# A change to a kernel

A Trainium2 kernel in raw Bass. Each change is traced through the code before it is run; then its result is given, and at the end why.

## The inputs

The reference program's inputs, by name, type and shape:

~~~text
x: float32 [6250, 128]
src: int32 [100000]
dst: int32 [100000]
edge_attr_16: float32 [100000, 16]
L0_gnn_Wq: float32 [128, 128]
L0_gnn_Wk: float32 [128, 128]
L0_gnn_Wv: float32 [128, 128]
L0_gnn_W0: float32 [128, 128]
L0_gnn_ln1_g: float32 [128]
L0_gnn_ln1_b: float32 [128]
L0_gnn_fc1_w: float32 [128, 512]
L0_gnn_fc1_b: float32 [512]
L0_gnn_fc2_w: float32 [512, 128]
L0_gnn_fc2_b: float32 [128]
L0_gnn_ln2_g: float32 [128]
L0_gnn_ln2_b: float32 [128]
L1_gnn_req_emb: float32 [1, 16]
L1_gnn_W1f: float32 [160, 128]
L1_gnn_b1f: float32 [128]
L1_gnn_W2f: float32 [128, 128]
L1_gnn_b2f: float32 [128]
L1_gnn_W1b: float32 [160, 128]
L1_gnn_b1b: float32 [128]
L1_gnn_W2b: float32 [128, 128]
L1_gnn_b2b: float32 [128]
L1_gnn_Wu: float32 [128, 128]
L1_gnn_bu: float32 [128]
L1_gnn_eps: float32 [1]
~~~

## The kernel

This version passes the check below. Parts that the changes do not touch are left out, as marked.

~~~python
from contextlib import ExitStack
import concourse.bass as bass
from concourse import mybir
F32 = mybir.dt.float32
BF16 = mybir.dt.bfloat16
I32 = mybir.dt.int32
ALU = mybir.AluOpType
ACT = mybir.ActivationFunctionType
AX_X = mybir.AxisListType.X
ds = bass.ds
P = 128
N = 6250
D = 128
E = 100000
H = 8
DH = D // H
FF = 512
FC = FF // P
# ... lines 19 to 22 left out
NT = 125
TILES = N // NT
GRP = 5
GROUPS = TILES // GRP
assert TILES * NT == N and GROUPS * GRP == TILES
AW = DH + 1
RW = H * AW
QKV = 3 * D
W = P
G = 14
# ... lines 33 to 54 left out
EG = 7
KE = EG * EA
KR = KE - EA
EN = EG * D
NE = G // EG
# ... lines 60 to 63 left out
def gnn_kernel(nc, x, src, dst, ea, wq, wk, wv, w0, ln1g, ln1b, fc1w, fc1b, fc2w, fc2b, ln2g, ln2b,
               req, w1f, b1f, w2f, b2f, w1b, b1b, w2b, b2b, wu, bu, eps, out):
    with ExitStack() as ctx:
        def dram(name, shape, dt):
            return nc.dram_tensor(name, shape, dt, kind="Internal").ap()
        def sb(name, shape, dt=F32):
            return ctx.enter_context(nc.sbuf_tensor(name, shape, dt))
        def sem(name):
            return ctx.enter_context(nc.semaphore(name))
# ... lines 73 to 83 left out
        xs = sb("xs", [P, TILES * D])
        nodes = sb("nodes", [P, NW])
        ident = sb("ident", [P, P])
        iota_row = sb("iota_row", [P, P])
        iota_col = sb("iota_col", [P, 1])
        ones = sb("ones", [P, P])
        w0_sb = sb("w0_sb", [P, D])
# ... lines 91 to 96 stand in the diff
        w2u = sb("w2u", [P, 3 * D])
        b2col = sb("b2col", [P, 2])
        bucol = sb("bucol", [P, 1])
        dbu = sb("dbu", [2, D])
        epsc = sb("epsc", [P, 1])
        eps_ln = sb("eps_ln", [P, 1])
        tab_sb = [sb(f"tab_sb{l}", [1, 5 * TE], I32) for l in range(2)]
        iters_sb = sb("iters_sb", [1, 4], I32)
        nj = [sb(f"nj{l}", [P, TE]) for l in range(2)]
        njc = sb("njc", [P, TE])
        ucol = sb("ucol", [P, TE])
        way_sb = sb("way_sb", [P, 2 * TE])
        eaT = sb("eaT", [KE + 1, 2 * NE * P])
        mark = sb("mark", [P, 4])
        ARENA = 32864
        arena = sb("arena", [P, ARENA])
# ... lines 113 to 153 left out
        w2wu = carve(4 * D)
# ... lines 155 to 176 left out
        nTa = carve(GRP * NT, 0)
        nTh = carve(GRP * P)
        res = carve(GRP * D)
        h1 = carve(GRP * D)
        h1c = carve(2 * GRP * D)
        ffT = carve(FC * GRP * P)
        norm1 = [carve(n) for n in (GRP * 6, GRP * 2, GRP, GRP, GRP)]
        norm2 = [carve(n) for n in (GRP * 6, GRP * 2, GRP, GRP, GRP)]
        nTx = carve(GRP * P)
        res2 = carve(GRP * D)
# ... lines 187 to 201 left out
        ps = ctx.enter_context(nc.psum_tensor("ps", [P, 8 * 512], F32))
        def bank(b, n=1):
            return ps[:, b * 512:(b + n) * 512]
        s_const = sem("s_const"); s_pool = sem("s_pool")
        s_w = sem("s_w"); s_w2 = sem("s_w2"); s_w3 = sem("s_w3"); s_w4 = sem("s_w4"); s_blk = sem("s_blk"); s_dst = sem("s_dst")
        s_x = [sem(f"s_x{k}") for k in range(GROUPS // 2)]
        s_xr = sem("s_xr")
        s_wmm = sem("s_wmm"); s_wcp = sem("s_wcp")
        s_xTp = sem("s_xTp"); s_xT = sem("s_xT"); s_kv = sem("s_kv")
        s_ca = sem("s_ca"); s_cv = sem("s_cv"); s_kvo = [sem(f"s_kvo{k}") for k in range(5)]
        s_pre = sem("s_pre"); s_d0 = sem("s_d0"); s_arr = sem("s_arr"); s_ea = sem("s_ea"); s_eac = sem("s_eac")
# ... lines 213 to 219 stand in the diff
        l_db = sem("l_db")
        l_qw = [sem(f"l_qw{k}") for k in range(2)]
        l_g = [[sem(f"l_g{u}_{k}") for k in range(NP_)] for u in range(RING)]
        l_hot = sem("l_hot"); l_sq = sem("l_sq"); l_hT = sem("l_hT"); l_q = sem("l_q"); l_prod = sem("l_prod")
        l_dif = sem("l_dif"); l_penl = sem("l_penl"); l_dcr = sem("l_dcr"); l_paq = sem("l_paq"); l_paqc = sem("l_paqc")
        l_ml = sem("l_ml"); l_lr = sem("l_lr"); l_xy = sem("l_xy"); l_cd = sem("l_cd"); l_d = sem("l_d"); l_e = sem("l_e")
        l_pva = sem("l_pva"); l_pvb = sem("l_pvb"); l_agg = sem("l_agg"); l_cur = sem("l_cur"); l_av = sem("l_av")
        l_ra = sem("l_ra"); l_avT = sem("l_avT"); l_over = sem("l_over")
        n_aT = sem("n_aT"); n_z = sem("n_z"); n_emb = sem("n_emb")
# ... lines 229 to 236 stand in the diff
        m_pool = sem("m_pool"); m_buf = sem("m_buf")
        m_ld = [sem(f"m_ld{k}") for k in range(RING)]
        m_at = [sem(f"m_at{k}") for k in range(RING)]
# ... lines 240 to 248 left out
        src_halves = src.rearrange("(h p c) -> p h c", h=2, c=EQ)
        v3 = lambda a, b: a.rearrange("p (b c) -> p b c", b=b)
# ... lines 251 to 254 left out
        by_tile = lambda i: nodes[:, 0:N].rearrange("f (p t) -> f t p", t=TILES)[:, ds(i * GRP, GRP), :]
        def bases(eng, *pairs):
            for s_, lag in pairs:
                eng.sem_inc(s_, BASE - lag)
        def counter(eng, name, start):
            c = eng.alloc_register(name)
            eng.reg_mov(c, start)
            return c
        def passes3(eng, one_pass):
# ... lines 264 to 271 stand in the diff
        def passes4(eng, one_pass, n, depth=3):
            for c in range(RING):
                one_pass(c, *(c - k if c >= k else None for k in range(depth + 1)))
            with eng.Fori(0, n) as i:
                for c in range(RING):
                    one_pass(c, *(i * RING + (c + RING - k) for k in range(depth + 1)))
            for c in range(depth):
                one_pass(c, *(n * RING + (c + RING - k) if k > c else None for k in range(depth + 1)))
        def linker(eng, s_):
            made = eng.alloc_register("made")
            eng.reg_mov(made, 0)
            def link(ins, apart=False):
                ins.then_inc(s_, 1)
                eng.reg_add(made, made, 1)
                if apart:
                    eng.wait_ge(s_, 1)
                eng.wait_ge(s_, made)
            return link
        @block.sync
        def _(sp):
            for k, w in enumerate((wk, wv, wq)):
# ... lines 293 to 295 left out
            for k in range(GROUPS // 2):
                sp.dma_start(v3(xs[:, :], TILES)[0:NT, k * span:(k + 1) * span, :], x_rows[:, k * span:(k + 1) * span, :]).then_inc(s_x[k], 16)
                if k == 0:
                    sp.dma_start(v3(xs[:, :], TILES)[NT:P, :, :], x_rows[0:P - NT, :, :]).then_inc(s_xr, 16)
            kvst_s = kvst.rearrange("p (u t d) -> p u t d", u=KVR, t=GRP)
            def store_rows(i):
# ... lines 302 to 304 left out
                sp.dma_start(by_row(kvq_tab, i * GRP, GRP)[:, :, 0:QKV], kvst_s[0:NT, u, :, :]).then_inc(s_kvo[u], 16)
# ... lines 306 to 314 left out
            def load_line(chunk):
                off = entry0(chunk, 0, NB * CH)
                sp.dma_start(dstb, d0[ds(off, DB)].rearrange("(a n) -> a n", a=1).to_broadcast([P, DB])).then_inc(l_db, 16)
# ... lines 318 to 337 left out
            def sp_edges(r, new, a_, b_, c_, e_):
# ... lines 339 to 357 left out
                if type(new) is int:
# ... lines 359 to 365 left out
            def late_loads(c):
                if c == 0:
# ... lines 368 to 371 left out
                    sp.dma_start(w0_sb[:, :], w0).then_inc(s_w4, 16)
                    sp.dma_start(fc1_sb[:, :], fc1w).then_inc(s_w4, 16)
                    sp.dma_start(fc2_sb[:, :, :], fc2w.rearrange("(c p) d -> p c d", p=P)).then_inc(s_w4, 16)
                if c == 1:
                    sp.wait_ge(s_tabo[1], 48)
                    sp.dma_start(tab_sb[1][:, :], tabs[1].rearrange("(a e) f -> a (e f)", a=1)).then_inc(s_tabi[1], 16)
                    sp.dma_start(nj[1][:, :], negs[1].rearrange("(a e) -> a e", a=1).to_broadcast([P, TE])).then_inc(s_tabi[1], 16)
                    sp.dma_start(way_sb[:, :], ways.rearrange("(a e) f -> a (e f)", a=1).to_broadcast([P, 2 * TE])).then_inc(s_tabi[1], 16)
# ... lines 380 to 385 stand in the diff
                    sp.dma_start(bucol[:, :], bu.rearrange("(p a) -> p a", a=1)).then_inc(s_w4, 16)
                    for h in range(2):
                        sp.dma_start(ea1[h * BASE1:h * BASE1 + HALF, :].rearrange("(p c) f -> p (c f)", p=EP),
                                     ea[h * HALF:(h + 1) * HALF, :].rearrange("(p c) f -> p (c f)", p=EP)).then_inc(s_eac, 16)
                if c in (2, 3):
                    w = (w1f, w1b)[c - 2]
                    sp.wait_ge(s_blk, 3)
                    for t in range(EG - 1):
                        sp.dma_start(w1blk[t * EA:(t + 1) * EA, (c - 2) * EN + t * D:(c - 2) * EN + (t + 1) * D],
                                     w[D:D + EA, :]).then_inc(s_w4, 16)
            for k in range(KVR):
                sp.wait_ge(s_kvo[k], 32)
            sp.sem_inc(s_init, 1)
# ... lines 399 to 406 left out
            for r in range(RING):
                sp.wait_ge(s_init, 3)
                sp.wait_ge(l_ix[r], all_i)
                sp.wait_ge(l_ld[r], all_d if r < 2 else all_f)
            sp.wait_ge(s_init, 3)
# ... lines 412 to 427 left out
            with sp.Fori(0, GROUPS) as i:
                sp.wait_ge(n_ys, i + 2)
                sp.dma_start(y_tab.rearrange("(p t w) d -> p t (w d)", t=TILES, w=2)[:, ds(i * GRP, GRP), :],
                             v3(yst[:, ds((i % 2) * (GRP * 2 * D), GRP * 2 * D)], GRP)[0:NT, :, :]).then_inc(n_yo, 16)
# ... lines 432 to 459 left out
            sp.wait_ge(n_yo, 16 * GROUPS)
# ... lines 461 to 467 left out
        def _(pool):
            g = nc.gpsimd
            g.memset(ident[:, :], 0.0).then_inc(s_const, 1)
# ... lines 471 to 484 left out
            def store_rows(i):
                pool.wait_ge(s_ca, acts(i * GRP + GRP - 1))
                pool.wait_ge(s_cv, vecs(i * GRP + GRP - 1))
                pool.dma_start(by_row(kvq_tab, i * GRP, GRP)[:, :, 0:QKV], kvst_s[0:NT, slots[i][0], :, :]).then_inc(s_kvo[slots[i][0]], 16)
# ... lines 489 to 491 left out
            spread = lambda l: pool.dma_start(first[:, 0:NB], firsts[l].rearrange("(a b) -> a b", a=1).to_broadcast([P, NB])).then_inc(s_first[l], 16)
# ... lines 493 to 512 left out
            for k, w in enumerate((w2f, w2b, wu)):
                pool.dma_start(w2wu[:, k * D:(k + 1) * D], w).then_inc(s_w2, 16)
            pool.dma_start(epsc[:, :], row(eps).to_broadcast([P, 1])).then_inc(s_w2, 16)
# ... lines 516 to 533 left out
            g.memset(penl, -BIG).then_inc(s_init, 1)
# ... lines 535 to 544 left out
            pool.dma_start(nj[0][:, :], negs[0].rearrange("(a e) -> a e", a=1).to_broadcast([P, TE])).then_inc(s_tabi[0], 16)
# ... lines 546 to 553 left out
            pool.sem_inc(s_init, 1)
            pool.wait_ge(s_init, 3)
# ... lines 556 to 561 left out
            def gather_chunk(r):
                pool.wait_ge(s_init, 3)
                pool.wait_ge(l_ix[r], landed)
                pool.wait_ge(l_pvb, slot_free)
                for k, (s0, n) in enumerate(PIECES):
                    if k:
                        pool.wait_ge(s_init, 3)
# ... lines 569 to 580 left out
            for r in range(RING):
                gather_chunk(r)
            with pool.Fori(0, n0):
                pool.reg_add(landed, landed, 16)
# ... lines 585 to 602 stand in the diff
            pool.wait_ge(m_buf, 4)
            pool.reg_mov(slot_free, BASE - RING + 1)
            pool.reg_mov(landed, 16)
            pool.wait_ge(s_tabi[1], 48)
            n1 = pool.value_load(iters_sb[0:1, 1:2], min_val=1, max_val=ITERS1)
            yg_s = yg.rearrange("p (u g d) -> p u g d", u=RING, g=G)
            def gather_edges(r):
# ... lines 610 to 612 left out
                for k, (s0, n) in enumerate(PIECES):
# ... lines 614 to 622 left out
            with pool.Fori(0, n1):
# ... lines 624 to 626 left out
        def _(act):
# ... lines 628 to 631 left out
            def act_first(i):
                act.wait_ge(s_xTp, i + 1)
                a.activation(v3(xT, 2)[:, i % 2, :], bank(0, 2)[:, 0:GRP * P], ACT.Copy).then_inc(s_xT, 1)
            act_first(0)
            for i in range(GROUPS):
                if i + 1 < GROUPS:
# ... lines 638 to 640 left out
                for t in range(GRP):
                    j = i * GRP + t
                    if j % 2 == 0:
                        act.wait_ge(s_kv, j + 1)
                        a.activation(kvst_s[0:NT, slots[i][0], t, :], bank(2 + j % 6)[0:NT, 0:QKV], ACT.Copy).then_inc(s_ca, 1)
            def first_loads():
# ... lines 647 to 650 left out
                for c in range(RING):
                    off = act.value_load(tab_sb[0][0:1, ds(5 * c, 1)], min_val=0, max_val=NB * CH)
                    if c == 0:
                        act.dma_start(dstb, d0[ds(off, DB)].rearrange("(a n) -> a n", a=1).to_broadcast([P, DB])).then_inc(l_db, 16)
# ... lines 655 to 660 left out
            a.activation(w2u[:, 0:2 * D], bank(0)[:, 0:2 * D], ACT.Copy).then_inc(s_wcp, 1)
            act.wait_ge(s_wmm, 2)
            a.activation(w1blk[KR:KE + 1, :].rearrange("p (k g d) -> p k g d", k=2, g=EG),
                         bank(1)[KR:KE + 1, 0:2 * D].rearrange("p (k d) -> p k d", k=2)[:, :, None, :].to_broadcast([KE + 1 - KR, 2, EG, D]),
                         ACT.Copy).then_inc(s_wcp, 1)
# ... lines 666 to 669 left out
            a.activation(w2u[:, 0:2 * D], bank(2)[:, 0:2 * D], ACT.Copy).then_inc(s_wcp, 1)
            a.activation(dbu[:, :], bank(3)[0:2, 0:D], ACT.Copy).then_inc(s_wcp, 1)
            act.wait_ge(s_init, 3)
# ... lines 673 to 683 left out
            def lane_masks(chunk, u, r):
                act.wait_ge(l_paq, plus2)
                pq_ = v3(paq, RING)[0:H, r, :]
                a.activation(pq_, pq_, ACT.Copy, scale=-BIG).then_inc(l_paqc, 1)
                line = dstb[:, 1:CH + 1]
                a.activation(line, line, ACT.Square, bias=njc[:, ds(chunk, 1)]).then_inc(l_sq, 1)
# ... lines 690 to 692 left out
                a.activation(ucol[:, ds(chunk, 1)], line[:, CH - 1:CH], ACT.Relu, scale=-1.0, bias=1.0)
                a.activation(hotT.rearrange("n (u g e) -> n u g e", u=2, g=G)[:, u, :, :], line.rearrange("n (e g) -> n g e", g=G),
                             ACT.Relu, scale=-1.0, bias=1.0).then_inc(l_hT, 1)
                act.reg_add(plus2, plus2, 1)
            def asked_from(chunk):
                return not (type(chunk) is int and chunk < 2)
            def penalties(u, r):
                act.wait_ge(l_dif, plus1)
                steps = v3(dif0, 2)[:, u, :]
                a.activation(v3(pen, RING)[:, r, :], steps, ACT.Copy, scale=-BIG)
                a.activation(v3(penl, RING)[:, r, 0:HW].rearrange("p (h g) -> p h g", h=H)[:, :, 1:G],
                             steps[:, None, 1:G].to_broadcast([P, H, G - 1]), ACT.Copy, scale=-BIG).then_inc(l_penl, 1)
                act.reg_add(plus1, plus1, 1)
            def act_edges(r, new, a_, b_, c_, e_):
                u = r % 2
                if b_ is not None:
                    a.activation(v3(dcr, 2)[:, u, :], v3(dcol, RING)[:, (r + 2) % RING, 1:G + 1], ACT.Identity,
                                 bias=nj[0][:, ds(b_, 1)]).then_inc(l_dcr, 1)
                if c_ is not None:
                    a.activation(uc[:, 1 - u:2 - u], ucol[:, ds(c_, 1)], ACT.Copy)
                    act.wait_ge(l_agg, minus3)
                    a.activation(v3(cur, 2)[:, 1 - u, :], bank(5)[:, 0:RW], ACT.Copy).then_inc(l_cur, 1)
                if e_ is not None:
                    base = act.value_load(tab_sb[0][0:1, ds(5 * e_ + 1, 1)], min_val=0, max_val=N)
                    act.wait_ge(l_ra, minus4)
                    a.activation(nodes[:, ds(base, W)], bank(7)[:, 0:W], ACT.Copy).then_inc(l_avT, 1)
# ... lines 719 to 732 left out
            for c in range(2):
                lane_masks(c, c, c)
            act.reg_mov(asked, BASE + NP_)
# ... lines 736 to 759 stand in the diff
                    act.wait_ge(n_y, out_ + 1)
                    act.wait_ge(n_yfree, out_ + 1)
                    y_ = yst[:, ds((out_ % 2) * (GRP * 2 * D), GRP * 2 * D)]
                    a.activation(y_[:, 0:(GRP - 1) * 2 * D], bank(2, 2)[:, 0:(GRP - 1) * 2 * D], ACT.Copy)
                    a.activation(y_[:, (GRP - 1) * 2 * D:GRP * 2 * D], bank(1)[:, D:3 * D], ACT.Copy).then_inc(n_ys, 1)
                if mid is not None:
                    for c in range(FC):
                        relu(mid, c)
                if old is not None:
# ... lines 769 to 783 stand in the diff
            act.wait_ge(m_buf, 4)
            act.wait_ge(s_tabi[1], 48)
            n1 = act.value_load(iters_sb[0:1, 1:2], min_val=1, max_val=ITERS1)
# ... lines 787 to 795 left out
            def act_rows(chunk, r, before):
# ... lines 797 to 799 left out
                a.activation(dcr1, v3(dcol1, RING)[:, r, :], ACT.Identity, bias=nj[1][:, ds(chunk, 1)]).then_inc(m_dcr, 1)
                a.activation(v3(sel, 2)[:, u, :], way_sb[:, ds(chunk * 2, 2)], ACT.Copy).then_inc(m_sel, 1)
            def act_attr(u, made_):
                act.wait_ge(m_eTp, made_)
                a.activation(v3(eaT, 2)[0:KE, u, :], bank(4)[0:KE, 0:NE * P], ACT.Copy).then_inc(m_eT, 1)
# ... lines 805 to 809 left out
            def act_msgs(r, new, a_, b_, c_):
# ... lines 811 to 821 left out
                if b_ is not None:
# ... lines 823 to 825 left out
                    a.activation(outT, bank(4)[:, NE * P:NE * P + W], ACT.Relu, bias=bucol[:, :]).then_inc(f_r, 1)
                if c_ is not None:
                    act.wait_ge(f_var, older)
                    a.activation(norm3[2], norm3[1][:, 1:2], ACT.Sqrt, bias=eps_ln[:, :]).then_inc(f_sd, 1)
# ... lines 830 to 836 left out
            passes4(act, act_msgs, n1)
        @block.tensor
        def _(pe):
# ... lines 840 to 847 stand in the diff
                    pe.wait_ge(s_xT, i)
                for t in range(GRP):
                    j = i * GRP + t
                    last = tp(bank(0, 2)[:, t * P:t * P + NT], xs[0:NT, j * D:(j + 1) * D], ident[0:NT, 0:NT])
                last.then_inc(s_xTp, 1)
            pe_first(0)
            for i in range(GROUPS):
                if i + 1 < GROUPS:
                    pe_first(i + 1)
                pe.wait_ge(s_xT, i + 1)
                for t in range(GRP):
# ... lines 859 to 861 left out
                    mm(bank(2 + j % 6)[0:NT, 0:QKV], v3(xT, 2)[:, i % 2, t * P:t * P + NT], wqkv[:, :]).then_inc(s_kv, 1)
# ... lines 863 to 866 left out
            for k in range(2):
                last = tp(bank(0)[:, k * D:(k + 1) * D], w2wu[:, k * D:(k + 1) * D], ident[:, :])
            last.then_inc(s_wmm, 1)
            for k in range(2):
                mm(bank(1)[0:KE + 1, k * D:(k + 1) * D], reql[:, :], w1r[:, k * D:(k + 1) * D], start=True, stop=False)
                last = mm(bank(1)[0:KE + 1, k * D:(k + 1) * D], reql_one[:, :], b1row[:, k * D:(k + 1) * D], start=False, stop=True)
            last.then_inc(s_wmm, 1)
            pe.wait_ge(s_wcp, 1)
            for k in range(2):
                mm(bank(2)[:, k * D:(k + 1) * D], w2u[:, k * D:(k + 1) * D], w2wu[:, 2 * D:3 * D])
            mm(bank(3)[0:2, 0:D], b2col[:, :], w2wu[:, 2 * D:3 * D]).then_inc(s_wmm, 1)
            pe.wait_ge(s_init, 3)
# ... lines 879 to 893 left out
            def queries(u, k, again):
                s0, n = PIECES[k]
                if k == 0:
                    pe.wait_ge(s_init, 3)
# ... lines 898 to 902 left out
                for t in range(n):
                    last = mm(bank(k)[:, t * D:(t + 1) * D], hotT_s[:, u, s0 + t, :], v3(qwin, 2)[:, u, :])
                last.then_inc(l_q, 1)
# ... lines 906 to 909 left out
            def pe_edges(r, new, a_, b_, c_, e_):
# ... lines 911 to 913 left out
                if a_ is not None:
                    ends = ml_s[:, (r + 3) % RING, :, :]
                    pe.wait_ge(l_ml, minus1)
                    tp(left_right[0:H, 0:P], ends[:, :, G - 1], ident[:, :])
                    tp(left_right[0:H, P:2 * P], ends[:, :, 0], ident[:, :]).then_inc(l_lr, 1)
                if b_ is not None:
# ... lines 920 to 923 left out
                    for t in range(G):
                        if t == PVA:
                            pe.wait_ge(l_pvb, minus2)
                        last = mm(sums, hot_s[:, u, t, :], contrib_s[:, u, t * RW:(t + 1) * RW], start=(t == 0), stop=(t == G - 1))
                    last.then_inc(l_agg, 1)
# ... lines 929 to 931 left out
                if a_ is not None:
                    pe.wait_ge(s_init, 3)
# ... lines 934 to 936 left out
                    tp(carried[:, 0:H], xb[0:H, 0:P], ident[0:H, 0:H])
                    tp(carried[:, H:2 * H], yb[0:H, 1:P + 1], ident[0:H, 0:H]).then_inc(l_cd, 1)
                if c_ is not None:
# ... lines 940 to 942 left out
                    tp(turned[:, 0:W], av, ident[:, :])
                    mm(turned[0:1, W:W + RW], uc[:, w:w + 1], cur_s[:, w, :]).then_inc(l_ra, 1)
# ... lines 945 to 948 left out
                    pe.reg_add(c, c, 1)
            for k in range(NP_):
                queries(0, k, False)
# ... lines 952 to 961 stand in the diff
                    last = mm(bank(4 + 2 * (c % 2), 2)[:, a0:a1], fc1_sb[:, c * P:(c + 1) * P], nTh[:, a0:a1])
                last.then_inc(n_f1, 1)
# ... lines 964 to 1001 stand in the diff
                            last = mm(bank(2, 2)[:, t * D:(t + 1) * D], v3(ffT, FC)[:, c, t * P:(t + 1) * P], fc2_sb[:, c, :],
# ... lines 1003 to 1014 stand in the diff
            mm(bank(7)[0:1, 0:1], ones[:, 0:1], ones[:, 0:1]).then_inc(m_buf, 1)
            pe.wait_ge(m_buf, 4)
            pe.wait_ge(s_w3, 32)
# ... lines 1018 to 1031 left out
            def attr_T(r):
                pe.wait_ge(m_at[r], landed_)
                for k in range(NE):
                    last = tp(bank(4)[0:KE, k * P:(k + 1) * P], eat_s[:, r, k * KE:(k + 1) * KE], ident[:, :])
                last.then_inc(m_eTp, 1)
            def attr(u, j, way):
                s0, n = PIECES[j]
                k, a0 = divmod(s0, EG)
                mm(bank(j)[:, 0:n * D], eaT_s[:, u, k * P:(k + 1) * P], w1blk[:, ds(way + a0 * D, n * D)]).then_inc(m_u, 1)
            def pe_msgs(r, new, a_, b_, c_):
                u = r % 2
                w = 1 - u
                if new is not None:
# ... lines 1045 to 1047 left out
                    mm(bank(6 + u)[0:2, W:2 * W], v3(sel, 2)[:, u, :], v3(hsum, 2)[:, u, :])
                    for k, (s0, n) in enumerate(PIECES):
                        pe.wait_ge(m_con, piece_)
                        for t in range(s0, s0 + n):
                            last = mm(bank(6 + u)[:, 0:W], yg_s[:, r, t, :], hot1_s[:, u, t, :], start=(t == 0), stop=(t == G - 1))
                        if k == NP_ - 1:
                            last.then_inc(m_agg, 1)
# ... lines 1055 to 1058 left out
                if a_ is not None:
# ... lines 1060 to 1063 left out
                    to = bank(4)[:, NE * P:NE * P + W]
                    mm(to, w2u[:, 0:D], acc1[:, ds(base, W)], start=True, stop=False)
                    mm(to, w2u[:, D:2 * D], acc1[:, ds(base + NW, W)], start=False, stop=False)
                    mm(to, w2u[:, 2 * D:3 * D], nodes[:, ds(base, W)], start=False, stop=False)
                    mm(to, dbu[:, :], deg[0:2, ds(base, W)], start=False, stop=True).then_inc(f_o, 1)
                if b_ is not None:
# ... lines 1070 to 1072 left out
                    tp(bank(5)[:, 0:D], outT, ident[:, :]).then_inc(f_tp, 1)
# ... lines 1074 to 1087 left out
            attr_T(2)
            passes4(pe, pe_msgs, n1)
        @block.vector
        def _(dve):
# ... lines 1092 to 1098 stand in the diff
            v.memset(reql[:, :], 0.0).then_inc(s_blk, 1)
            v.memset(b2col[:, :], 0.0).then_inc(s_blk, 1)
            dve.wait_ge(s_dst, 32)
            v.tensor_copy(dstf[0:EP], dsti[0:EP]).then_inc(s_pre, 1)
            ts(v3(srcb, 2)[0:EP, 0, :], v3(srci, 2)[0:EP, 0, :], 2.0, None, ALU.mult)
            ts(v3(srcb, 2)[0:EP, 1, :], v3(srci, 2)[0:EP, 1, :], 2.0, 1.0, ALU.mult, ALU.add).then_inc(s_pre, 1)
            dve.wait_ge(s_pre, 2)
            ts(srci[0:EP], srci[0:EP], 3.0, None, ALU.mult).then_inc(s_pre, 1)
# ... lines 1107 to 1109 left out
            def chunk_table(l):
# ... lines 1111 to 1114 left out
                link(tt(nch[:, 0:nv], first[:, 1:nv + 1], first[:, 0:nv], ALU.subtract))
                link(ts(nch[:, 0:nv], nch[:, 0:nv], 1.0 / W, -0.5 * (W - 1) / W, ALU.mult, ALU.add))
                v.tensor_copy(spos[:, 0:nv], first[:, 0:nv])
                link(ts(nch[:, 0:nv], nch[:, 0:nv], MAGIC, None, ALU.add))
                link(ts(nch[:, 0:nv], nch[:, 0:nv], -MAGIC, 1.0, ALU.add, ALU.add))
                link(v.tensor_tensor_scan(cum[:, 0:nv], ones[:, 0:nv], nch[:, 0:nv], 0.0, op0=ALU.mult, op1=ALU.add))
                step = float(W)
                link(tt(nch[:, 0:nv], cum[:, 0:nv], nch[:, 0:nv], ALU.subtract))
                link(ts(nch[:, 0:nv], nch[:, 0:nv], -step, None, ALU.mult))
                link(tt(spos[:, 0:nv], spos[:, 0:nv], nch[:, 0:nv], ALU.add))
                link(ts(col[0:1, 0:1], cum[0:1, nv - 1:nv], -float(RING), None, ALU.add))
                link(ts(hotv[0:1, 0:64], iota_r[0:1, :], col[0:1, 0:1], 0.0, ALU.is_lt, ALU.add, accum_out=col[0:1, 1:2]))
# ... lines 1127 to 1130 left out
                link(ts(hotv[0:rows_, 0:nv], cum[0:rows_, 0:nv], k, 0.0, ALU.is_le, ALU.add, accum_out=which))
                link(ts(hotv[0:rows_, 0:nv], iota_row[0:rows_, 0:nv], which, None, ALU.is_equal))
                link(tt(hotv[0:rows_, 0:nv], hotv[0:rows_, 0:nv], spos[0:rows_, 0:nv], ALU.mult))
                link(v.tensor_reduce(off, hotv[0:rows_, 0:nv], AX_X, ALU.add))
                link(ts(tile, k, step, None, ALU.mult))
                link(tt(off, off, tile, ALU.add))
                end = (N, N - 1)[l]
                link(ts(below, which, float(nv), float(2 * E), ALU.is_ge, ALU.mult))
                link(tt(off, off, below, ALU.add))
                link(ts(off, off, float(end), None, ALU.min))
                entry = tbe[0:rows_, 0:5].bitcast(I32)
                if l:
                    link(ts(way, which, float(BLK), None, ALU.is_ge))
                    ts(entry[:, 0:1], which, float(CH), None, ALU.mult)
                    ts(entry[:, 1:2], off, float(N - W), None, ALU.min)
                    v.scalar_tensor_tensor(entry[:, 2:3], way, float(NW), off, ALU.mult, ALU.add)
                    v.tensor_copy(entry[:, 4:5], off)
                    ts(entry[:, 3:4], way, float(EN), None, ALU.mult)
                    ts(tbe[0:rows_, 5:6], off, -1.0, None, ALU.mult)
                    ts(tbe[0:rows_, 7:8], way, -1.0, 1.0, ALU.mult, ALU.add)
                    link(v.tensor_copy(tbe[0:rows_, 8:9], way))
                else:
                    ts(entry[:, 0:1], which, float(CH), None, ALU.mult)
                    v.tensor_copy(entry[:, 1:2], off)
                    ts(entry[:, 2:5], tbe[0:rows_, 10:13], 0.0, None, ALU.mult)
                    link(ts(tbe[0:rows_, 5:6], off, -1.0, None, ALU.mult))
# ... lines 1157 to 1161 left out
            for i in range(GROUPS):
                if slots[i][1]:
                    dve.wait_ge(s_kvo[slots[i][0]], 16 * slots[i][1])
                for t in range(GRP):
                    j = i * GRP + t
                    if j % 2:
                        dve.wait_ge(s_kv, j + 1)
                        v.tensor_copy(kvst_s[0:NT, slots[i][0], t, :], bank(2 + j % 6)[0:NT, 0:QKV]).then_inc(s_cv, 1)
# ... lines 1170 to 1173 left out
            v.tensor_copy(columns, iota_row[:, :])
            dve.wait_ge(s_tabi[0], 32)
            ts(njc[:, :], nj[0][:, :], iota_col[:, :], None, ALU.subtract).then_inc(s_njc, 1)
            dve.wait_ge(s_tabo[0], 32)
# ... lines 1178 to 1185 stand in the diff
            minus1 = counter(dve, "dve_minus1", BASE)
            minus2 = counter(dve, "dve_minus2", BASE - 1)
            minus3 = counter(dve, "dve_minus3", BASE - 2)
            minus4 = counter(dve, "dve_minus4", BASE - 3)
# ... lines 1190 to 1201 left out
            def steps(u, r):
                dve.wait_ge(s_init, 3)
                dve.wait_ge(l_ld[r], landed_h)
                tt(v3(dif0, 2)[:, u, :], dcol_s[:, r, 1:DC], dcol_s[:, r, 0:DC - 1], ALU.subtract).then_inc(l_dif, 1)
                if r == RING - 1:
                    dve.reg_add(landed_h, landed_h, 32)
            def lanes(r):
                dve.wait_ge(s_init, 3)
# ... lines 1210 to 1213 left out
                tt(pq_[:, 0, :], more[:, G - 2, :], line[:, 0, :], ALU.subtract)
                tt(pq_[:, 1, :], more[:, G - 1, :], line[:, 1, :], ALU.subtract).then_inc(l_paq, 1)
                dve.reg_add(landed_l, landed_l, 16)
            def scores(r, k):
# ... lines 1218 to 1221 left out
                tt(keys, v3(bank(k)[:, 0:n * D], n), keys, ALU.mult).then_inc(l_prod, 1)
                dve.wait_ge(l_prod, piece_)
                done = v.tensor_reduce(sco_s[:, r, :].rearrange("p (h g) -> p g h", h=H)[:, s0:s0 + n, :],
                                       keys.rearrange("p g (h w) -> p g h w", h=H), AX_X, ALU.add)
                if k == NP_ - 1:
                    link(done)
                dve.reg_add(piece_, piece_, 1)
            def local_max(r):
# ... lines 1230 to 1232 left out
                scan(ml_s[:, r, ::-1], pl[:, HW:0:-1], fl[:, ::-1], -BIG, op0=ALU.add, op1=ALU.max).then_inc(l_ml, 1)
            def across(r):
# ... lines 1235 to 1239 left out
                scan(yb[0:H, 0:P][:, ::-1], qa[:, ::-1], bank(4)[0:H, P:2 * P][:, ::-1], -BIG, op0=ALU.add, op1=ALU.max).then_inc(l_xy, 1)
            def differences(r):
# ... lines 1242 to 1250 left out
                stt(dcar[0:1, :], left[0:1, :], pn[0:1, 0:1], byh(m2)[0:1, :, 0], ALU.add, ALU.subtract).then_inc(l_d, 1)
            def averages(u, r, c_):
                sums = cur_s[:, u, :].rearrange("p (h w) -> p h w", h=H)
                dve.wait_ge(l_cur, minus3)
                if not (type(c_) is int and c_ == 0):
                    dve.wait_ge(l_ra, minus4)
                    dve.wait_ge(l_avT, minus4)
                    link(stt(ctmp[0:1, :].rearrange("p (h w) -> p h w", h=H), bank(7)[0:1, W:W + RW].rearrange("p (h w) -> p h w", h=H),
                             hot_s[0:1, u, 0, 0:1], fac_s[0:1, r, :, None].to_broadcast([1, H, AW]), ALU.mult, ALU.mult))
                    link(tt(cur_s[0:1, u, :], cur_s[0:1, u, :], ctmp[0:1, :], ALU.add))
                link(ts(rden, sums[:, :, DH], 1e-9, None, ALU.add))
                link(v.reciprocal(rden, rden))
                tt(av.rearrange("p (h w) -> p h w", h=H), sums[:, :, 0:DH], rden[:, :, None].to_broadcast([P, H, DH]), ALU.mult).then_inc(l_av, 1)
            def masks(u):
                dve.wait_ge(l_dcr, minus2)
                tt(hot_s[:, u, :, :], columns[:, None, :].to_broadcast([P, G, P]), dcr_s[:, u, :, None].to_broadcast([P, G, P]),
                   ALU.is_equal).then_inc(l_hot, 1)
            def weighted(u, r):
                for s0, s1, done in ((0, PVA, l_pva), (PVA, G, l_pvb)):
                    tt(contrib_s[:, u, s0:s1, :, 0:DH], kv_s[:, r, s0:s1, D:2 * D].rearrange("p g (h w) -> p g h w", h=H),
                       weights.rearrange("p (g h) -> p g h", g=G)[:, s0:s1, :, None].to_broadcast([P, s1 - s0, H, DH]), ALU.mult).then_inc(done, 1)
# ... lines 1272 to 1301 left out
            steps(0, 0)
            for c in range(2):
                lanes(c)
# ... lines 1305 to 1311 stand in the diff
                link(last, apart=True)
                for t in range(GRP):
                    last = v.bn_aggr(norm[1][:, 2 * t:2 * t + 2], norm[0][:, t * 6:(t + 1) * 6])
                last.then_inc(var, 1)
            def normalise(to, t3, norm):
                link(v.reciprocal(norm[3], norm[2]))
                for t in range(GRP):
                    last = ts(to[:, t, :], t3[:, t, :], norm[1][:, 2 * t:2 * t + 1], norm[3][:, t:t + 1], ALU.subtract, ALU.mult)
                return last
# ... lines 1321 to 1333 stand in the diff
                    dve.wait_ge(n_z, old + 1)
                    statistics(q3, n_v[1], norm2)
# ... lines 1336 to 1363 stand in the diff
            n1 = dve.value_load(iters_sb[0:1, 1:2], min_val=1, max_val=ITERS1)
            bases(dve, (m_hot, 0), (m_hid, 0), (m_acc, 0), (f_x, 0), (f_var, 0), (f_out, 0))
            last_ = counter(dve, "dve_last", BASE)
# ... lines 1367 to 1376 left out
            def dve_hot(u, formed):
                dve.wait_ge(m_dcr, formed)
                link(tt(hot1_s[:, u, :, :], columns1[:, None, :].to_broadcast([P, G, W]), dcr1[:, :, None].to_broadcast([P, G, W]),
                        ALU.is_equal))
                v.tensor_reduce(v3(hsum, 2)[:, u, :], hot1_s[:, u, :, :].rearrange("p g n -> p n g"), AX_X, ALU.add).then_inc(m_hot, 1)
            def hidden_rows(u, j):
# ... lines 1383 to 1386 left out
                tt(rows_, v3(bank(j)[:, 0:n * D], n), rows_, ALU.add).then_inc(m_hid, 1)
                dve.reg_add(block_, block_, 1)
            def dve_msgs(r, new, a_, b_, c_):
# ... lines 1390 to 1408 left out
                if a_ is not None:
# ... lines 1410 to 1412 left out
                    tt(degs, degs, bank(6 + w)[0:2, W:2 * W], ALU.add).then_inc(m_acc, 1)
                if new is not None:
                    dve_hot(w, next_)
                if b_ is not None:
                    tt(outT, outT, nodes[:, ds(base, W)], ALU.add).then_inc(f_x, 1)
                if c_ is not None:
# ... lines 1419 to 1421 left out
                    ts(v3(fout, 2)[:, w, :], bank(5)[:, 0:D], norm3[1][:, 0:1], norm3[3], ALU.subtract, ALU.mult).then_inc(f_out, 1)
# ... lines 1423 to 1450 left out
~~~

## The check

Each version is built for the chip and then run in the instruction-level simulator with its race detector on. The run must end, and the outputs must be finite and agree with the reference within bounds. A version can fail by a data race, a semaphore race, a deadlock, NaN or inf, wrong values, a read of memory that it has not written, or a refusal by the build. The simulator fills memory that was never written with NaN and refuses most reads of bytes that still belong to an earlier tile. The race detector takes semaphore waits and drains, with what follows from them, as order. Queue order serves between TensorE's matmuls and transposes, except in the row-tile case below; on another engine it does not order a compute instruction's write after an earlier compute instruction's read, whatever the distance. It also counts as data races, when nothing orders them, two engines on one PSUM bank and 32-partition quadrant, reads included; two matmuls from different row tiles of one tiling mode into one bank and quadrant; and two Pool instructions in which different Q7 cores both read or both write the same 16 partitions, the cores being counted from each operand's start partition. A wait on an engine's compute instruction covers its earlier compute instructions. Most reads of SBUF or PSUM bytes last written under another tensor's name are refused, padding included.

## Change 1, to the kernel above

~~~diff
--- before.py
+++ after.py
@@ -91,6 +91,8 @@
         fc1_sb = sb("fc1_sb", [P, FF])
         fc2_sb = sb("fc2_sb", [P, FC, D])
         fc1b_sb = sb("fc1b_sb", [P, FC])
+        fc1b_all = sb("fc1b_all", [P, FC])
+        ln1_cols = sb("ln1_cols", [P, 2])
         rows = sb("rows", [P, 5, D])
         w1x = sb("w1x", [P, 2 * D])
         w1blk = sb("w1blk", [KE + 1, 2 * EN])
@@ -213,7 +215,7 @@
         s_first = [sem(f"s_first{l}") for l in range(2)]
         s_tab = sem("s_tab"); s_tabo = [sem(f"s_tabo{l}") for l in range(2)]
         s_tabi = [sem(f"s_tabi{l}") for l in range(2)]
-        s_dv = sem("s_dv"); s_wq = sem("s_wq"); s_init = sem("s_init"); s_bank = sem("s_bank"); s_wu = sem("s_wu")
+        s_dv = sem("s_dv"); s_wq = sem("s_wq"); s_init = sem("s_init");
         s_njc = sem("s_njc")
         l_ix = [sem(f"l_ix{k}") for k in range(RING)]
         l_ld = [sem(f"l_ld{k}") for k in range(RING)]
@@ -229,8 +231,8 @@
         n_v = [sem(f"n_v{k}") for k in range(3)]
         n_s = [sem(f"n_s{k}") for k in range(3)]
         n_r = [sem(f"n_r{k}") for k in range(2)]
-        n_n1 = sem("n_n1")
-        n_h1 = sem("n_h1"); n_hTp = sem("n_hTp")
+        n_n1 = sem("n_n1"); n_xb = sem("n_xb"); n_res = sem("n_res")
+        n_b1 = sem("n_b1"); n_b1s = sem("n_b1s"); n_fc1 = sem("n_fc1"); n_hTp = sem("n_hTp")
         n_hT = sem("n_hT"); n_f1 = sem("n_f1"); n_f1s = sem("n_f1s"); n_f2 = sem("n_f2")
         n_h1c = sem("n_h1c"); n_x1 = sem("n_x1"); n_x1c = sem("n_x1c"); n_xTp = sem("n_xTp"); n_xT = sem("n_xT")
         n_y = sem("n_y"); n_ys = sem("n_ys"); n_yo = sem("n_yo"); n_yfree = sem("n_yfree")
@@ -264,8 +266,9 @@
             one_pass(0, None, None, None)
             one_pass(1, 0, None, None)
             one_pass(2, 1, 0, None)
-            with eng.Fori(0, GROUPS - 3) as i:
+            with eng.Fori(0, GROUPS - 4) as i:
                 one_pass(i + 3, i + 2, i + 1, i)
+            one_pass(GROUPS - 1, GROUPS - 2, GROUPS - 3, GROUPS - 4)
             one_pass(None, GROUPS - 1, GROUPS - 2, GROUPS - 3)
             one_pass(None, None, GROUPS - 1, GROUPS - 2)
             one_pass(None, None, None, GROUPS - 1)
@@ -380,6 +383,8 @@
                     for k, t in enumerate((ln1g, ln1b, fc2b, ln2g, ln2b)):
                         sp.dma_start(rows[:, k, :], row(t).to_broadcast([P, D])).then_inc(s_w4, 16)
                     sp.dma_start(fc1b_sb[:, :], fc1b.rearrange("(c p) -> p c", p=P), allow_slow_non_contiguous=True).then_inc(s_w4, 16)
+                    for k, t in enumerate((ln1g, ln1b)):
+                        sp.dma_start(ln1_cols[:, k:k + 1], t.rearrange("(p a) -> p a", a=1)).then_inc(s_w4, 16)
                 if c == 2:
                     for k, w in enumerate((w1f, w1b)):
                         sp.dma_start(w1x[:, k * D:(k + 1) * D], w[0:D, :]).then_inc(s_w4, 16)
@@ -585,18 +590,27 @@
                 for r in range(RING):
                     gather_chunk(r)
             pool.wait_ge(l_over, 4)
-            pool.wait_ge(s_w4, 16 * (12 + 2 * (EG - 1)))
+            pool.wait_ge(s_w4, 16 * (14 + 2 * (EG - 1)))
             def pool_pass(new, mid, old, out_):
                 if new is not None:
-                    pool.wait_ge(n_h1, new + 1)
-                    g.tensor_tensor(v3(h1c[:, ds((new % 2) * (GRP * D), GRP * D)], GRP), v3(h1, GRP),
-                                    rows[:, 2:3, :].to_broadcast([P, GRP, D]), ALU.add).then_inc(n_h1c, 1)
+                    x3 = v3(xs[:, ds(new * (GRP * D), GRP * D)], GRP)
+                    c3 = v3(h1c[:, ds((new % 2) * (GRP * D), GRP * D)], GRP)
+                    pool.wait_ge(n_v[0], new + 1)
+                    g.tensor_tensor(x3, x3, rows[:, 4:5, :].to_broadcast([P, GRP, D]), ALU.add).then_inc(n_xb, 1)
+                    pool.wait_ge(n_n1, new + 1)
+                    g.tensor_tensor(c3, v3(h1, GRP), rows[:, 0:1, :].to_broadcast([P, GRP, D]), ALU.mult).then_inc(n_h1c, 1)
+                    pool.wait_ge(n_h1c, scaled)
+                    pool.reg_add(scaled, scaled, 2)
+                    g.tensor_tensor(c3, c3, rows[:, 1:2, :].to_broadcast([P, GRP, D]), ALU.add).then_inc(n_h1c, 1)
                 if mid is None and old is None and out_ is None:
                     g.memset(acc1, 0.0).then_inc(m_pool, 1)
                     g.memset(deg[0:2, :], 0.0).then_inc(m_pool, 1)
                 if old is not None:
                     pool.wait_ge(n_xT, old + 1)
                     g.tensor_copy(by_tile(old), v3(nTx, GRP)[:, :, 0:NT]).then_inc(n_x1c, 1)
+            g.tensor_tensor(rows[:, 1:2, :], rows[:, 1:2, :], rows[:, 2:3, :], ALU.add).then_inc(m_pool, 1)
+            pool.wait_ge(m_pool, 1)
+            scaled = counter(pool, "scaled", 1)
             pool.sem_inc(n_x1c, 1)
             passes3(pool, pool_pass)
             pool.wait_ge(n_yo, 16 * GROUPS)
@@ -736,24 +750,24 @@
             passes4(act, act_edges, n0, 4)
             a.activation(mark[:, 2:3], eps_ln[:, :], ACT.Copy).then_inc(l_over, 1)
             act.wait_ge(l_over, 4)
-            act.wait_ge(s_w4, 16 * (12 + 2 * (EG - 1)))
+            act.wait_ge(s_w4, 16 * (14 + 2 * (EG - 1)))
             def sqrt(k, at, norm):
                 act.wait_ge(n_v[k], at + 1)
                 a.activation(norm[2], v3(norm[1], GRP)[:, :, 1], ACT.Sqrt, bias=eps_ln[:, :]).then_inc(n_s[k], 1)
             def relu(new, c):
                 act.wait_ge(n_f1, new * FC + (c + 1))
                 a.activation(v3(ffT, FC)[:, c, :], bank(4 + 2 * (c % 2), 2)[:, 0:GRP * P], ACT.Relu,
-                             bias=fc1b_sb[:, c:c + 1]).then_inc(n_f1s, 1)
+                             bias=fc1b_all[:, c:c + 1]).then_inc(n_f1s, 1)
             def normalised(to, t3, norm):
                 for t in range(GRP):
                     last = a.activation(to[:, t, :], t3[:, t, :], ACT.Identity, scale=norm[3][:, t:t + 1], bias=norm[4][:, t:t + 1])
                 return last
             def act_pass(new, mid, old, out_):
-                if new is not None:
+                if type(new) is int and new == 0:
                     a.activation(v3(nTa, GRP), by_tile(new), ACT.Copy).then_inc(n_aT, 1)
                 if mid is not None:
                     act.wait_ge(n_hTp, mid + 1)
-                    a.activation(nTh, bank(0, 2)[:, 0:GRP * P], ACT.Copy).then_inc(n_hT, 1)
+                    a.activation(nTh, bank(6, 2)[:, 0:GRP * P], ACT.Copy).then_inc(n_hT, 1)
                 if old is not None:
                     sqrt(1, old, norm2)
                 if out_ is not None:
@@ -769,15 +783,26 @@
                     sqrt(2, old, norm2)
                     act.wait_ge(n_r[1], old + 1)
                     normalised(v3(res2, GRP), v3(res2, GRP), norm2).then_inc(n_x1, 1)
+                if new is not None and not (type(new) is int and new == GROUPS - 1):
+                    act.wait_ge(n_emb, new + 1)
+                    a.activation(v3(nTa, GRP), by_tile(new + 1), ACT.Copy).then_inc(n_aT, 1)
                 if new is not None:
                     sqrt(0, new, norm1)
-                    act.wait_ge(n_r[0], new + 1)
-                    normalised(v3(res, GRP), v3(res, GRP), norm1).then_inc(n_n1, 1)
                 if old is not None:
                     act.wait_ge(n_xTp, old + 2)
                     act.wait_ge(n_x1c, old + 1)
                     a.activation(nTx, bank(0, 2)[:, 0:GRP * P], ACT.Copy).then_inc(n_xT, 1)
+                if new is not None:
+                    act.wait_ge(n_r[0], new + 1)
+                    if mid is not None:
+                        act.wait_ge(n_hTp, mid + 1)
+                        act.wait_ge(n_h1c, mid * 2 + 2)
+                    normalised(v3(h1, GRP), v3(res, GRP), norm1).then_inc(n_n1, 1)
             act.sem_inc(n_ys, 1)
+            act.wait_ge(n_b1, 1)
+            for c in range(FC):
+                a.activation(fc1b_all[:, c:c + 1], bank(4)[:, c:c + 1], ACT.Identity, bias=fc1b_sb[:, c:c + 1]).then_inc(n_b1s, 1)
+            act.wait_ge(n_b1s, FC)
             passes3(act, act_pass)
             act.wait_ge(n_yo, 16 * GROUPS)
             a.activation(mark[:, 3:4], eps_ln[:, :], ACT.Copy).then_inc(m_buf, 1)
@@ -840,8 +865,7 @@
             mm = nc.tensor.matmul
             tp = nc.tensor.transpose
             pe.wait_ge(s_const, 5)
-            pe.wait_ge(s_bank, 1)
-            pe.wait_ge(s_wq, 1)
+            pe.wait_ge(s_wq, 2)
             def pe_first(i):
                 pe.wait_ge(s_x[i // 2], 16)
                 if i:
@@ -952,10 +976,10 @@
             passes4(pe, pe_edges, n0, 4)
             mm(bank(1)[0:1, 0:1], ones[:, 0:1], ones[:, 0:1]).then_inc(l_over, 1)
             pe.wait_ge(l_over, 4)
-            pe.wait_ge(s_w4, 16 * (12 + 2 * (EG - 1)))
-            def transposes(src, done):
+            pe.wait_ge(s_w4, 16 * (14 + 2 * (EG - 1)))
+            def transposes(to, src, done):
                 for t in range(GRP):
-                    last = tp(bank(0, 2)[:, t * P:(t + 1) * P], src[:, t * D:(t + 1) * D], ident[:, :])
+                    last = tp(to[:, t * P:(t + 1) * P], src[:, t * D:(t + 1) * D], ident[:, :])
                 last.then_inc(done, 1)
             def hidden(mid, c):
                 for a0, a1 in ((0, 512), (512, GRP * P)):
@@ -964,38 +988,43 @@
             def rows_y(t):
                 return bank(2, 2)[:, t * 2 * D:(t + 1) * 2 * D] if t < GRP - 1 else bank(1)[:, D:3 * D]
             def pe_pass(new, mid, old, out_):
-                if mid is not None:
-                    pe.wait_ge(n_h1, mid + 1)
+                if new is not None:
                     if out_ is not None:
                         pe.wait_ge(n_xT, out_ + 1)
-                    transposes(h1, n_hTp)
+                        pe.wait_ge(n_ys, out_ + 1)
+                    if type(new) is int and 0 < new < 3:
+                        pe.wait_ge(n_res, new)
+                    pe.wait_ge(n_aT, new + 1)
+                    for t in range(GRP):
+                        last = mm(bank(0, 2)[0:NT, t * D:(t + 1) * D], nTa[:, t * NT:(t + 1) * NT], w0_sb[:, :])
+                    last.then_inc(n_emb, 1)
+                if mid is not None:
+                    pe.wait_ge(n_n1, mid + 1)
+                    if not (type(mid) is int and mid == 0):
+                        pe.wait_ge(n_f1s, mid * FC)
+                    transposes(bank(6, 2), h1, n_hTp)
                 if old is not None:
                     pe.wait_ge(n_z, old + 1)
                 if out_ is not None:
                     pe.wait_ge(n_xT, out_ + 1)
                     for t in range(GRP):
-                        if t == GRP - 1 and mid is not None:
-                            pe.wait_ge(n_hT, mid + 1)
                         last = mm(rows_y(t), nTx[:, t * P:(t + 1) * P], w1x[:, :])
                     last.then_inc(n_y, 1)
                 if mid is not None:
                     pe.wait_ge(n_hT, mid + 1)
+                    if type(mid) is int and mid == 0:
+                        pe.wait_ge(n_fc1, 1)
+                        pe.wait_ge(n_b1s, FC)
                     hidden(mid, 0)
                     hidden(mid, 1)
-                if out_ is not None:
-                    pe.wait_ge(n_ys, out_ + 2)
-                if new is not None:
-                    pe.wait_ge(n_aT, new + 1)
-                    for t in range(GRP):
-                        last = mm(bank(0, 2)[0:NT, t * D:(t + 1) * D], nTa[:, t * NT:(t + 1) * NT], w0_sb[:, :])
-                    last.then_inc(n_emb, 1)
-                if mid is not None:
                     for c in range(2, FC):
                         pe.wait_ge(n_f1s, mid * FC + (c - 1))
                         hidden(mid, c)
+                    if out_ is not None:
+                        pe.wait_ge(n_ys, out_ + 2)
                     for t in range(GRP):
                         if t == GRP - 2 and old is not None:
-                            turn_rows(new, old)
+                            turn_rows(new, old, out_)
                         for c in range(FC):
                             if t == 0:
                                 pe.wait_ge(n_f1s, mid * FC + (c + 1))
@@ -1003,12 +1032,17 @@
                                       start=(c == 0), stop=(c == FC - 1))
                     last.then_inc(n_f2, 1)
                 elif old is not None:
-                    turn_rows(new, old)
-            def turn_rows(new, old):
-                if new is not None:
-                    pe.wait_ge(n_v[0], new + 1)
+                    turn_rows(new, old, out_)
+            def turn_rows(new, old, out_):
+                if out_ is not None:
+                    pe.wait_ge(n_ys, out_ + 2)
+                if new is not None:
+                    pe.wait_ge(n_res, new + 1)
                 pe.wait_ge(n_x1, old + 1)
-                transposes(res2, n_xTp)
+                transposes(bank(0, 2), res2, n_xTp)
+            for c in range(FC):
+                last = mm(bank(4)[:, c:c + 1], fc1_sb[:, c * P:(c + 1) * P], ln1_cols[:, 1:2])
+            last.then_inc(n_b1, 1)
             pe.sem_inc(n_xTp, 1)
             passes3(pe, pe_pass)
             pe.wait_ge(n_ys, GROUPS + 1)
@@ -1092,7 +1126,7 @@
             v = nc.vector
             tt, ts = v.tensor_tensor, v.tensor_scalar
             link = linker(dve, s_dv)
-            v.memset(ps[:, :], 0.0).then_inc(s_bank, 1)
+            v.memset(ps[:, :], 0.0).then_inc(s_wq, 1)
             dve.wait_ge(s_w, 48)
             ts(wqkv[:, 2 * D:QKV], wqkv[:, 2 * D:QKV], DH ** -0.5, None, ALU.mult).then_inc(s_wq, 1)
             v.memset(w1blk[:, :], 0.0).then_inc(s_blk, 1)
@@ -1178,8 +1212,8 @@
             chunk_table(1)
             dve.wait_ge(s_w2, 16 * 11)
             link(ts(epsc[:, :], epsc[:, :], 1.0, None, ALU.add))
-            ts(w2u[:, 2 * D:3 * D], w2wu[:, 2 * D:3 * D], epsc[:, :], None, ALU.mult).then_inc(s_wu, 1)
-            dve.wait_ge(s_wu, 1)
+            ts(w2u[:, 2 * D:3 * D], w2wu[:, 2 * D:3 * D], epsc[:, :], None, ALU.mult).then_inc(s_wq, 1)
+            dve.wait_ge(s_wq, 3)
             dve.wait_ge(s_init, 3)
             n0 = dve.value_load(iters_sb[0:1, 0:1], min_val=1, max_val=ITERS0)
             now = counter(dve, "dve_now", BASE + 1)
@@ -1305,7 +1339,7 @@
             passes4(dve, dve_edges, n0, 4)
             v.memset(mark[:, 0:1], 0.0).then_inc(l_over, 1)
             dve.wait_ge(l_over, 4)
-            dve.wait_ge(s_w4, 16 * (12 + 2 * (EG - 1)))
+            dve.wait_ge(s_w4, 16 * (14 + 2 * (EG - 1)))
             def statistics(t3, var, norm):
                 for t in range(GRP):
                     last = v.bn_stats(norm[0][:, t * 6:(t + 1) * 6], t3[:, t, :])
@@ -1321,13 +1355,13 @@
             def scales(norm, done):
                 link(v.reciprocal(norm[3], norm[2]))
                 v.scalar_tensor_tensor(norm[4], v3(norm[1], GRP)[:, :, 0], -1.0, norm[3], ALU.mult, ALU.mult).then_inc(done, 1)
-            r3, q3, h3 = v3(res, GRP), v3(res2, GRP), v3(h1, GRP)
+            r3, q3 = v3(res, GRP), v3(res2, GRP)
             rowb = lambda k: rows[:, k:k + 1, :].to_broadcast([P, GRP, D])
             def dve_pass(new, mid, old, out_):
                 xg = lambda at: v3(xs[:, ds(at * (GRP * D), GRP * D)], GRP)
                 if old is not None:
                     dve.wait_ge(n_f2, old + 1)
-                    dve.wait_ge(n_h1c, old + 1)
+                    dve.wait_ge(n_h1c, old * 2 + 2)
                     dve.wait_ge(n_xTp, old + 1)
                     hc3 = v3(h1c[:, ds((old % 2) * (GRP * D), GRP * D)], GRP)
                     tt(q3, hc3, v3(bank(2, 2)[:, 0:GRP * D], GRP), ALU.add).then_inc(n_z, 1)
@@ -1336,28 +1370,29 @@
                     dve.wait_ge(n_s[1], old + 1)
                     link(normalise(q3, q3, norm2))
                     link(tt(q3, q3, rowb(3), ALU.mult))
-                    link(tt(q3, q3, rowb(4), ALU.add))
+                    dve.wait_ge(n_xb, old + 1)
                     link(tt(q3, q3, xg(old), ALU.add))
                     statistics(q3, n_v[2], norm2)
                     dve.wait_ge(n_s[2], old + 1)
                     scales(norm2, n_r[1])
                 if new is not None:
                     dve.wait_ge(n_emb, new + 1)
-                    link(tt(r3, xg(new), v3(bank(0, 2)[:, 0:GRP * D], GRP), ALU.add))
+                    if mid is not None:
+                        dve.wait_ge(n_n1, mid + 1)
+                    if out_ is not None:
+                        dve.wait_ge(n_ys, out_ + 2)
+                    tt(r3, xg(new), v3(bank(0, 2)[:, 0:GRP * D], GRP), ALU.add).then_inc(n_res, 1)
+                    dve.wait_ge(n_res, new + 1)
                     statistics(r3, n_v[0], norm1)
                     dve.wait_ge(n_s[0], new + 1)
                     scales(norm1, n_r[0])
-                    dve.wait_ge(n_n1, new + 1)
-                    link(tt(r3, r3, rowb(0), ALU.mult))
-                    if mid is not None:
-                        dve.wait_ge(n_hTp, mid + 1)
-                        dve.wait_ge(n_h1c, mid + 1)
-                    tt(h3, r3, rowb(1), ALU.add).then_inc(n_h1, 1)
             dve.wait_ge(s_xr, 16)
+            dve.wait_ge(n_b1, 1)
+            ts(fc1_sb[:, :], fc1_sb[:, :], ln1_cols[:, 0:1], None, ALU.mult).then_inc(n_fc1, 1)
             passes3(dve, dve_pass)
             dve.wait_ge(n_y, GROUPS)
             dve.wait_ge(n_x1c, GROUPS + 1)
-            dve.wait_ge(m_pool, 2)
+            dve.wait_ge(m_pool, 3)
             v.memset(mark[:, 0:1], 0.0).then_inc(m_buf, 2)
             dve.wait_ge(m_buf, 4)
             dve.wait_ge(s_tabi[1], 48)
~~~

### Trace

1. Hunks in order.
- New SBUF tensors `fc1b_all` and `ln1_cols`.
- `s_bank` and `s_wu` go, folded into `s_wq`. `n_h1` goes. `n_xb`, `n_res`, `n_b1`, `n_b1s` and `n_fc1` come.
- `passes3` loops GROUPS-4 times and unrolls pass (9,8,7,6).
- SP loads `ln1_cols` (two DMAs on `s_w4`).
- Pool adds ln2b into `xs`, builds `h1c` from `h1` in two steps, and adds `rows[2]` into `rows[1]`.
- ACT reads `nTh` from banks 6-7, fetches `nTa` one pass ahead, and writes `h1`.
- PE emits the embedding matmul first, puts the h1 transposes in banks 6-7, and computes a bias in bank 4.
- DVE drops the gamma/beta work and scales `fc1_sb`.

2. Counts. `s_w4` has 3 (w0, fc1, fc2) + 5 rows + 1 fc1b + 2 new + 2 w1x + 1 bucol = 14, plus 2*(EG-1). All four printed waits say 14. The `s_wq` increments are memset 1, wqkv 2, w2u 3, all on DVE in order; PE waits 2 and DVE waits 3. `m_pool` gets the row add and two memsets, 3 in all; DVE waits 3. New SBUF is 24 bytes before padding and net semaphores rise by two; nothing printed puts either at a limit.

3. Does the algebra hold? Now `h1` is the bare normalised value. `fc1_sb[d,:]` is scaled by `ln1_cols[:,0:1]`, which is per input feature, the contraction partition. Bias c is `fc1_sb[:,cP:(c+1)P].T @ beta` plus `fc1b_sb[:,c]`. The residual is h1*gamma + (beta + fc2b). The second residual is q3*ln2g + (x + ln2b). These equal the old expressions up to rounding.

4. Is beta multiplied by the unscaled fc1? DVE waits `n_b1` 1 before `ts(fc1_sb...)`, and PE raises it on the last of the four bias matmuls, which complete in order. PE waits `n_fc1` 1 and `n_b1s` 4 before `hidden(0,0)`, so scaled weights are used and ACT has left bank 4. ACT waits `n_b1s` 4 itself before any relu reads `fc1b_all`. Each bias column is a single start=True matmul, so clearing the bank's bits loses no sum.

5. Pool. `rows[:,1]` is written, then `m_pool` 1 is waited before the passes. `scaled` starts at 1 and steps by 2: new=0 waits 1, new=4 waits 9, new=9 waits 19, against counts 2*new+1. Users wait `old*2+2` and `mid*2+2`, the second increment. Both operands start at partition 0, so each core stays on its own 16 partitions.

6. Does Pool change `xs` before the first residual reads it? It waits `n_v[0] >= new+1`; DVE raises that after the `n_res` wait and the statistics, so the read is complete. DVE's later use waits `n_xb >= old+1`. Rows NT:P come by `s_xr`, waited by DVE before any pass, and Pool follows through `n_v[0]`.

7. `h1c` slots: new=4 and old=2 share slot 0. In that pass DVE reads slot 0 for `n_z`, then later raises `n_v[0]` to 5, which Pool waits. For `h1`, ACT's overwrite waits `n_hTp mid+1` (PE read) and `n_h1c mid*2+2` (Pool read). For `res`, DVE waits `n_n1 mid+1`, which also frees `norm1[3]` and `norm1[4]` from ACT.

8. `nTa`. Pass 0 copies group 0, PE uses it, ACT waits `n_emb` 1 and copies group 1, `n_aT` = 2; pass 1 waits 2. Loop pass 8 copies group 9; the unrolled pass 9 copies none. The last count is 10 and the wait is 10. Pool writes `by_tile(old)` while ACT reads `by_tile(new+1)`: columns 50p+5i onward, different i, hence disjoint.

9. Banks 0-1, middle pass (4,3,2,1). Embedding: earlier x1 transposes were read by ACT (`n_xT` 2), and the earlier y in bank 1 was read (`n_ys` 2, since it starts at 1). The earlier embedding was read by DVE, because the previous `turn_rows` waited `n_res` 4. Early passes: new=1 waits `n_res` 1 and new=2 waits 2; pass 2 has old=0, so `turn_rows` waits 3 before pass 3.

10. Can DVE read the embedding in bank 1 while PE writes y's fifth tile, or ACT reads it? By the Trainium skill's PSUM page a shared bank and quadrant collides even at disjoint columns. DVE waits `n_ys >= out_+2`, raised after ACT's bank 1 copy, which follows `n_y`. That excludes both. The x1 transposes then wait `n_ys out_+2` and `n_res new+1`. Drain pass (None,None,9,8) waits `n_ys` 10 in `turn_rows`; the read of embedding 9 was covered in pass 9.

11. Banks 2-3: y follows `n_z old+1`, and f2 follows `n_ys out_+2`. In the final pass out_=9 the preceding y read was waited in pass (None,None,9,8).

12. Banks 6-7: transposes wait `n_f1s mid*4`, all relus of the previous group. `hidden(mid,1)` waits `n_hT mid+1`, after ACT's copy. Bank 4 is covered by the same f1s wait, and `hidden(mid,2)` waits relu 0, `hidden(mid,3)` relu 1. `nTh` is rewritten after `n_hTp`, which trails all hidden matmuls of mid-1.

13. Deadlock in pass (4,3,2,1)? PE needs `n_aT` 5, `n_n1` 4 and `n_xT` 2 from ACT's previous pass, then `n_z` 3 from DVE's start. y lets ACT raise `n_ys` 3; relus run; sqrt 2 lets DVE reach the residual and raise `n_res` 5. ACT normalises x1 before waiting on `n_v[0]`. PE's `turn_rows` has `n_res` 5 and `n_x1` 3, giving `n_xTp` 4; ACT copies `nTx`, needing `n_x1c` 3 from Pool's previous pass, then writes `h1`. Pool's waits `n_v[0]`, `n_n1` and `n_xT` all follow. Had ACT waited `n_n1`'s inputs before x1, a cycle would need checking; it does not. In pass (None,9,8,7) the new-terms fall away and the rest stands.

14. `nTx` overwrite: `n_xTp old+2` follows PE's y reads, `n_x1c` covers Pool. Rows 125-127 of bank 0 hold earlier content from the initial `ps` memset, transposes or edge work, and stores keep only 0:NT.

15. Weighing. The riskiest new access is DVE's read of bank 1 beside y's fifth tile; `dve.wait_ge(n_ys, out_ + 2)` closes it. Left-out lines could still hold a stale count or a semaphore limit, but none shows. The forecast is a pass.

Verdict before the run: it passes the check (chance of passing: 85 in 100).

### Result

The version passed the check. It also gave the right result on a Trainium2 chip.

## Why change 1 passed

A near version failed with a data race:

~~~text
PsumBankConflict: PSUM bank conflict (core 0): PE WRITE(ps) and the earlier DVE READ(ps) both use PSUM bank 0, partitions 0-31, and nothing orders them: the earlier instruction is DVE instruction #1787 and engine PE is only synchronized with DVE instructions through #1785.
Prior Instruction I-6835 : DVE TensorTensor wait:S[n_emb]>=1 out=[dt.float32@arena_set+1265:[[32864, 128], [1, 640]]] in=[dt.float32@xs_set:[[6400, 128], [1, 640]], dt.float32@ps_set:[[4096, 128], [1, 640]]] op=AluOpType.add  update:S[n_res]++1
[cut]
~~~

From that version to this one:

~~~diff
--- before.py
+++ after.py
@@ -993,4 +993,6 @@
                         pe.wait_ge(n_xT, out_ + 1)
                         pe.wait_ge(n_ys, out_ + 1)
+                    if type(new) is int and 0 < new < 3:
+                        pe.wait_ge(n_res, new)
                     pe.wait_ge(n_aT, new + 1)
                     for t in range(GRP):
~~~

The weak place is the embedding matmul into `bank(0, 2)`, which this change moves to the front of `pe_pass`. In the kernel before the change it came after `pe.wait_ge(n_h1, mid + 1)`, and `n_h1` followed DVE's read of the previous embedding.

In its new place, pass new=1 has `out_` None, and `n_aT` 2 shows only that ACT saw `n_emb` 1. It says nothing of DVE's read of `bank(0, 2)`. The wait `pe.wait_ge(n_n1, mid + 1)` comes later. The added `pe.wait_ge(n_res, new)` closes the gap: `n_res` 1 at new=1, 2 at new=2. From new=3 on, the preceding `turn_rows` has waited for `n_res` 3, 4 and so on.

The near version lacks just those two lines. Its message names a DVE add waiting for `S[n_emb]>=1`, reading 640 columns of `ps` and raising `n_res`: the first group's residual. The PE write is not named in the lines shown. Pass 0 gives PE no `mid`, `old` or `out_` work, so its next write to bank 0 after the first embedding is the embedding of new=1. PE was ordered only through DVE #1785, and the read is #1787.

The deciding rule, PE and DVE never unordered on one bank and quadrant, stands in the message and in the Trainium skill's PSUM page. The near version on a chip: not run.

The trace in hindsight. The forecast was right. Step 9 decided it: it gives "new=1 waits `n_res` 1 and new=2 waits 2", and then `turn_rows` waiting 3 before pass 3; the first two of these waits are exactly what the near version lacks. The recounted totals hold: `s_w4` 14 besides the block loads, `m_pool` 3, `scaled` 1, 9 and 19, `n_aT` 10. Step 15 singled out the bank 1 read beside y's fifth tile; the near version's run shows that the early-pass bank 0 write was also a place to fail. Step 14 leaned on left-out edge work for the contents of rows 125 to 127. The pass settles the doubts of step 15 about stale counts and a semaphore limit in left-out lines.

To carry over. When a software-pipelined PSUM write moves earlier in its pass, check the first passes separately for a wait on the previous reader, since waits guarded by `old` or `out_` do not yet exist there.
